# A change to a kernel

A Trainium2 kernel in raw Bass. Each change is traced through the code before it is run; then its result is given, and at the end why.

## The inputs

The reference program's inputs, by name, type and shape:

~~~text
L0_attn_x: float32 [2, 2048, 256]
L0_attn_Wq: float32 [2, 128, 256]
L0_attn_Wk: float32 [128, 256]
L0_attn_Wv: float32 [128, 256]
L0_attn_Wo: float32 [256, 256]
L0_ffn_Wg: float32 [256, 8]
L0_ffn_bg: float32 [8]
L0_ffn_Wt: float32 [256, 1]
L0_ffn_bt: float32 [1]
L0_ffn_W1: float32 [8, 256, 1024]
L0_ffn_b1: float32 [8, 1024]
L0_ffn_W2: float32 [8, 1024, 256]
L0_ffn_b2: float32 [8, 256]
L0_c: float32 [2, 256]
L0_wmod: float32 [256, 1536]
~~~

## The kernel

This version passes the check below. Parts that the changes do not touch are left out, as marked.

~~~python
from contextlib import ExitStack
import concourse.bass as bass
from concourse import mybir
F32 = mybir.dt.float32
F32R = mybir.dt.float32r
ALU = mybir.AluOpType
ACT = mybir.ActivationFunctionType
AX_X = mybir.AxisListType.X
P = 128
B, T, D = 2, 2048, 256
HS, NH = 128, 2
E, FF = 8, 1024
KD = D // P
NT = T // P
TILES = B * NT
FT = FF // P
UNIT = 4
UTOK = UNIT * P
UNITS = TILES // UNIT
QKV = (NH + 2) * HS
ROT = (NH + 1) * HS
SCALE = float(HS) ** -0.5
EPS = 1e-5
XS = 6
PT_SLOTS = 3
NG = E + 1
MAX_THRESHOLD = 0.125
GT = NT // 2
WO_STEPS = 7
G1_STEPS, G2_STEPS = 2, 12
PAIRS = 2
FS = FT // 2
GROUPS = B * E * PAIRS * FS
SLOTS = 4
RING = 5
SPLIT_STEPS = 12
def ok(t):
    return 0 <= t < NT
def groups_of(t):
    return (t + 2) // 2
def blocks_of(t, g):
    return range(2 * g, min(2 * g + 2, t + 1))
def chunks_of(t):
    return t // 4 + 1
def stages_by_kind():
    kinds = {k: [(k, t, 0) for t in range(NT)] for k in ("hT", "qkv", "rope", "rotT", "O", "Y", "gate")}
    kinds.update({k: [(k, s, 0) for s in range(-3, NT + 2)] for k in ("norm", "rstd", "xn")})
    kinds["wo"] = [("wo", 0, 0)]
    kinds.update({k: [(k, half, 0) for half in range(NT // GT)] for k in ("G1", "G2")})
    kinds["normT"] = [("normT", s, 0) for s in range(-2, NT + 3)]
    for k in ("S", "M", "E"):
        kinds[k] = [(k, t, 4 * h + c) for t in range(NT) for h in range(NH) for c in range(chunks_of(t))]
    kinds["N"] = [("N", t, h) for t in range(NT) for h in range(NH)]
    for k in ("T", "PV"):
        kinds[k] = [(k, t, g) for t in range(NT) for g in range(groups_of(t))]
    return kinds
STAGES = stages_by_kind()
AT = {stage: n + 1 for stages in STAGES.values() for n, stage in enumerate(stages)}
TOTAL = {kind: len(stages) for kind, stages in STAGES.items()}
def parts_of(stage):
# ... lines 61 to 63 left out
    if kind == "S":
        was = t if head else t - 1
        after = [("rotT", t, 0, "DVE")]
        if ok(was) and chunk < chunks_of(was):
            after.append(("E", was, (1 - head) * 4 + chunk, "ACT"))
        return [("PE", 1.25 * w + 53 * (chunk == chunks_of(t) - 1), after)]
# ... lines 70 to 122 left out
        before = [("hT", t + 1, 0, "POOL")]
# ... lines 124 to 127 left out
PATIENCE = {
# ... lines 129 to 135 left out
PASS_ON = 220
def order_stages(patience):
# ... lines 138 to 148 left out
    while heads:
        best = None
        for (engine, kind), i in heads.items():
            stage, length, after = queues[engine, kind][i]
            if engine == "PE" and kind in ("T", "normT"):
                bank = f"T{turn % 2}"
            elif engine == "PE" and kind in ("qkv", "Y", "rotT"):
                bank = "M"
            else:
                bank = None
            if bank and last_in[bank]:
                after = after + [(*last_in[bank], reader[last_in[bank][0]])]
            if kind == "T" and engine in ("PE", "ACT") and i >= PT_SLOTS:
                after = after + [(*STAGES["PV"][i - PT_SLOTS], "PE")]
            if any(x not in ends for x in after):
                continue
            start = max([free[engine]] + [ends[x] + (PASS_ON if x[3] != engine else 60) for x in after
                                          if not (engine == "PE" and kind == "T" and x[0] == "PV")])
            rank = (start + patience[engine].get(kind, 0), start)
            if best is None or rank < best[0]:
# ... lines 169 to 179 left out
ORDER, _ = order_stages(PATIENCE)
def turns(kinds, banks):
    bank, before, last = {}, {}, [None] * banks
    for n, stage in enumerate(stage for stage in ORDER["PE"] if stage[0] in kinds):
        bank[stage], before[stage] = n % banks, last[n % banks]
        last[n % banks] = stage
    return bank, before
T_BANK, T_BEFORE = turns(("T", "normT"), 2)
_, M_BEFORE = turns(("qkv", "Y", "rotT"), 1)
def adaln_block(nc, x, wqkvT, woT, wgt, bgt, w1, b1, w2, b2, c, wmod, cos, sin, ident, mask, out):
    xf = x.rearrange("b (t p) d -> p (b t) d", p=P)
    of = out.rearrange("b (t p) d -> p (b t) d", p=P)
    x1_dram = nc.dram_tensor("x1_scratch", [P, TILES, D], F32).ap()
    gT_dram = nc.dram_tensor("gates_scratch", [B, NT * E, P], F32).ap()
    outer = ExitStack()
    with outer:
        def sem(name):
            return outer.enter_context(nc.semaphore(name))
        def psum(name, shape):
            return outer.enter_context(nc.psum_tensor(name, shape, F32))
        def keep(name, shape, dt=F32):
            return outer.enter_context(nc.sbuf_tensor(name, shape, dt))
# ... lines 202 to 204 left out
        m_ps = psum("m_ps", [P, 512])
        h2f = keep("h2f", [P, B, PAIRS, KD, 2 * UTOK])
        w1_raw = keep("w1_raw", [P, 2, KD, 2 * P])
        w2_raw = keep("w2_raw", [P, 2, 2, D])
# ... lines 209 to 249 left out
        pe_prod, pe_down, pe_y = sem("pe_prod"), sem("pe_down"), sem("pe_y")
        act_p1, act_g, act_hi = sem("act_p1"), sem("act_g"), sem("act_hi")
        dve_u2, dve_u3, dve_c22 = sem("dve_u2"), sem("dve_u3"), sem("dve_c22")
        dve_c21, dve_c12, dve_lo = sem("dve_c21"), sem("dve_c12"), sem("dve_lo")
        dve_evict, pool_acc = sem("dve_evict"), sem("pool_acc")
        pe_turn, dve_turn, pool_out = sem("pe_turn"), sem("dve_turn"), sem("pool_out")
        pe_fin, dve_fin, pool_fin, dve_out = sem("pe_fin"), sem("dve_fin"), sem("pool_fin"), sem("dve_out")
        l_x1 = [sem(f"l_x1_{i}") for i in range(4)]
        s_out = [sem(f"s_out{i}") for i in range(4)]
        def load_weights(eng, q):
            e, f = q // FS % E, q % FS
            eng.dma_start(w1_raw[:, q % 2, :, :], w1[e].rearrange("(k p) n -> p k n", p=P)[
                :, :, f * 2 * P:(f + 1) * 2 * P]).then_inc(l_raw[q % 2], 16)
            eng.dma_start(w2_raw[:, q % 2, :, :], w2[e, f * 2 * P:(f + 1) * 2 * P, :].rearrange(
                "(i p) n -> p i n", p=P)).then_inc(l_raw[q % 2], 16)
        def split_weights(pool, q, hi, lo, both):
# ... lines 266 to 268 left out
            if q > 0:
                pool.wait_ge(pool_split, first)
            nc.gpsimd.tensor_tensor(w_sums[:, 0, :], a[:, 0, 1, :], a[:, 1, 1, :], ALU.add).then_inc(pool_split, 1)
            nc.gpsimd.tensor_tensor(w_sums[:, 2, :], a[:, 0, 0, :], a[:, 0, 1, :],
                                    ALU.subtract).then_inc(pool_split, 1)
            nc.gpsimd.tensor_copy(hi[:, 0, :], a[:, 0, 0, :]).then_inc(pool_split, 1)
            nc.gpsimd.tensor_copy(hi[:, 1:3, :], a[:, 1, :, :]).then_inc(pool_split, 1)
            pool.wait_ge(pool_split, first + 1)
            nc.gpsimd.tensor_tensor(w_sums[:, 1, :], w_sums[:, 0, :], a[:, 0, 0, :],
                                    ALU.subtract).then_inc(pool_split, 1)
            nc.gpsimd.tensor_copy(both[:, :, 0, :], w2_raw[:, q % 2, :, :]).then_inc(pool_split, 1)
            pool.wait_ge(pool_split, first + 5)
            nc.gpsimd.tensor_tensor(w_sums[:, 3, :], a[:, 1, 0, :], w_sums[:, 1, :],
                                    ALU.subtract).then_inc(pool_split, 1)
            nc.gpsimd.tensor_tensor(lo[:, 0, :], a[:, 0, 0, :], hi[:, 0, :].bitcast(F32),
                                    ALU.subtract).then_inc(pool_split, 1)
            nc.gpsimd.tensor_tensor(lo[:, 1:3, :], a[:, 1, :, :], hi[:, 1:3, :].bitcast(F32),
                                    ALU.subtract).then_inc(pool_split, 1)
            pool.wait_ge(pool_split, first + 7)
            nc.gpsimd.tensor_copy(hi[:, 3:7, :], w_sums[:]).then_inc(pool_split, 1)
            nc.gpsimd.tensor_tensor(both[:, :, 1, :], w2_raw[:, q % 2, :, :], both[:, :, 0, :].bitcast(F32),
                                    ALU.subtract).then_inc(pool_split, 1)
            pool.wait_ge(pool_split, first + 10)
            nc.gpsimd.tensor_tensor(lo[:, 3:7, :], w_sums[:], hi[:, 3:7, :].bitcast(F32),
                                    ALU.subtract).then_inc(pool_split, 1)
        def wait_alone(eng, *waits):
            waits = [(w, v if isinstance(v, int) else eng.to_reg(v)) for w, v in waits]
            eng.wait_ge(l_ident, 16)
            for w in waits:
                eng.wait_ge(*w)
        attention = ExitStack()
        with attention:
            def sb(name, shape, dt=F32):
                return attention.enter_context(nc.sbuf_tensor(name, shape, dt))
# ... lines 303 to 326 left out
            def h2_cols(b, t):
                return h2f[:, b, t // 8, :, t % 8 * P:(t % 8 + 1) * P]
# ... lines 329 to 338 left out
            def done(sem_, b, kind, t, g=0, times=1, minus=0):
                return (sem_, b * (TOTAL[kind] * times) + AT[kind, t, g] * times - minus)
            def batch_end(eng, b):
                wait_alone(eng, (act_hf, (b + 1) * TOTAL["normT"]),
                           (dve_G2, b * (NT // GT * G2_STEPS) + NT // GT * G2_STEPS),
                           (dve_x1, b * NT + NT))
            attention_block = ExitStack()
            block = attention_block.enter_context(nc.Block())
            def free_after(n):
                return max(t for t in range(NT) if t % XS == n % XS)
# ... lines 349 to 385 left out
            def x_loaded(b, t):
                per = len(range(t % XS, NT, XS))
                return s_x[t % XS], b * (per * 16) + (t // XS + 1) * 16
            @block.tensor
            def _(pe):
# ... lines 391 to 408 left out
                def m_bank_free(b, stage):
                    was = M_BEFORE[stage]
                    if was:
                        reader = {"qkv": act_V, "Y": dve_x1, "rotT": dve_rot}[was[0]]
                        pe.wait_ge(*done(reader, b, *was))
                def t_bank_free(b, stage):
                    was = T_BEFORE[stage]
                    if was:
                        pe.wait_ge(*done(dve_T if was[0] == "T" else act_hf, b, *was))
                for b in range(B):
                    for stage in ORDER["PE"]:
                        kind, t, g = stage
                        if kind == "S":
# ... lines 422 to 425 left out
                            was = t if h else t - 1
                            if ok(was) and chunk < chunks_of(was):
                                pe.wait_ge(*done(act_E, b, "E", was, (1 - h) * 4 + chunk))
                            w = min(512, (t + 1) * P - chunk * 512)
                            keys = slice(chunk * 512, chunk * 512 + w)
                            diag = chunk == chunks_of(t) - 1
                            q1, q2 = (q[:, t % 2, h * P:(h + 1) * P] for q in (q_hi, q_lo))
# ... lines 433 to 449 left out
                        elif kind == "PV":
# ... lines 451 to 460 left out
                            for j in blocks_of(t, g):
                                r = slice((j % 2) * NH * P, (j % 2 + 1) * NH * P)
                                nc.tensor.matmul(o, v_hi[:, j, :], pT_hi[:, slot, r], start=(j == 0), stop=False)
                                nc.tensor.matmul(o, v_hi[:, j, :], pT_lo[:, slot, r], start=False, stop=False)
# ... lines 465 to 602 left out
            def _(dve):
                made = [0]
                def step(ins):
                    made[0] += 1
                    ins.then_inc(s_pre_d, 1)
                    dve.wait_ge(s_pre_d, made[0])
# ... lines 609 to 626 left out
                for b in range(B):
                    nc.vector.tensor_copy(mod_b[:].unsqueeze(1), mod_cols[:, b:b + 1, :, :]).then_inc(s_batch, 1)
                    for kind, t, g in ORDER["DVE"]:
# ... lines 630 to 653 left out
                        elif kind == "gate":
# ... lines 655 to 657 left out
                            nc.vector.tensor_tensor(logits[:, t, :], o_ps[:, NH * P:NH * P + NG], bgt_sb[:],
                                                    ALU.add).then_inc(dve_logits, 1)
                        elif kind == "G1":
                            made = lambda n: dve.wait_ge(*done(dve_G1, b, "G1", t, 0, G1_STEPS, G1_STEPS - n))
                            tiles = slice(t * GT, (t + 1) * GT)
                            dve.wait_ge(*done(dve_logits, b, "gate", t * GT + GT - 1))
                            if t > 0:
# ... lines 665 to 669 left out
                        elif kind == "G2":
                            def step(ins, n):
                                ins.then_inc(dve_G2, 1)
                                dve.wait_ge(*done(dve_G2, b, "G2", t, 0, G2_STEPS, G2_STEPS - n))
# ... lines 674 to 684 left out
                            step(nc.vector.scalar_tensor_tensor(row_b[:], row_a[:], 0.0, row_a[:],
                                                                ALU.is_equal, ALU.add), 10)
                            step(nc.vector.reciprocal(thr_b[:], row_b[:]), 11)
                            nc.vector.tensor_tensor(gates[:, b * NT + t * GT:b * NT + (t + 1) * GT, :], weights[:],
                                                    wide(thr_b), ALU.mult).then_inc(dve_G2, 1)
                        elif kind == "rope":
# ... lines 691 to 698 left out
                            nc.vector.tensor_tensor(turned(rot, 1), turned(rot_c, 1), turned(rot_s, 0),
                                                    ALU.add).then_inc(dve_odd, 1)
                        elif kind == "rotT":
                            dve.wait_ge(*done(act_rot, b, "rotT", t, 0, 2))
# ... lines 703 to 707 left out
                        elif kind == "Y":
# ... lines 709 to 716 left out
                            nc.vector.scalar_tensor_tensor(y0_sb[:], m_ps[:, 0:D], rsums[:, 0:1], x_sb[:, t % XS, :],
                                                           ALU.mult, ALU.add).then_inc(dve_y0, 1)
                            dve.wait_ge(*done(dve_y0, b, "Y", t))
                            if t >= 2:
                                dve.wait_ge(*done(dve_xn, b, "xn", t))
                            dve.wait_ge(s_st[t % 2], b * (NT // 2 * 16) + t // 2 * 16 + 16)
                            nc.vector.scalar_tensor_tensor(x1_sb[:, t % 2, :], m_ps[:, D:2 * D], rsums[:, 1:2],
                                                           y0_sb[:], ALU.mult, ALU.add).then_inc(dve_x1, 1)
                        elif kind == "norm":
                            s = t
# ... lines 727 to 741 left out
                            def step(ins, n):
                                ins.then_inc(dve_wo, 1)
                                dve.wait_ge(*done(dve_wo, b, "wo", 0, 0, WO_STEPS, WO_STEPS - n))
# ... lines 745 to 768 left out
                    batch_end(dve, b)
            @block.gpsimd
            def _(pool):
                pool.wait_ge(l_wqkv, 16)
                nc.gpsimd.tensor_copy(wqkv_hi[:], wqkv_raw).then_inc(s_pre_p, 1)
                pool.wait_ge(s_pre_p, 1)
                nc.gpsimd.tensor_tensor(wqkv_lo[:], wqkv_raw, wqkv_hi[:].bitcast(F32),
                                        ALU.subtract).then_inc(s_pre_p, 1)
                pool.wait_ge(s_pre_p, 2)
                for b in range(B):
                    for kind, t, g in ORDER["POOL"]:
                        if kind == "hT":
                            pool.wait_ge(*done(act_hT, b, "hT", t))
                            nc.gpsimd.tensor_tensor(hT_lo[:], hf[:], hT_hi[:].bitcast(F32),
                                                    ALU.subtract).then_inc(pool_hT, 1)
                        elif kind == "qkv":
                            pool.wait_ge(*done(act_V, b, "qkv", t))
                            nc.gpsimd.tensor_tensor(v_lo[:, t, :], qkv[:, ROT:QKV], v_hi[:, t, :].bitcast(F32),
                                                    ALU.subtract).then_inc(pool_V, 1)
                        elif kind == "rope":
                            half = lambda a: a[:, 0:ROT].rearrange("p (n i) -> p n i", i=HS // 2)
                            if t == 0:
                                pool.wait_ge(l_cos, 16)
# ... lines 792 to 795 left out
                            for to, table, made in ((rot_c, cos_sb, pool_cos), (rot_s, sin_sb, pool_sin)):
                                nc.gpsimd.tensor_tensor(half(to), half(qkv),
                                                        table[:, t:t + 1, :].broadcast_to(
                                                            [P, 2 * (NH + 1), HS // 2]),
                                                        ALU.mult).then_inc(made, 1)
                        elif kind == "norm":
                            wait_alone(pool, done(dve_norm, b, "norm", t))
                            nc.gpsimd.tensor_scalar(var_eps[:], mv[:, :, 1], EPS, None, ALU.add).then_inc(pool_var, 1)
                        elif kind == "rstd":
                            made = lambda n: done(pool_ln, b, "rstd", t, 0, 4, 4 - n)
                            pool.wait_ge(*done(act_rstd, b, "norm", t))
                            nc.gpsimd.tensor_tensor(rs1[:], rs0[:], rs0[:], ALU.mult).then_inc(pool_ln, 1)
                            pool.wait_ge(*made(1))
                            nc.gpsimd.tensor_tensor(rs2[:], rs1[:], var_eps[:], ALU.mult).then_inc(pool_ln, 1)
                            wait_alone(pool, made(2))
                            nc.gpsimd.tensor_scalar(rs3[:], rs2[:], -0.5, 1.5, ALU.mult, ALU.add).then_inc(pool_ln, 1)
                            pool.wait_ge(*made(3))
                            if t > -3:
                                pool.wait_ge(*done(dve_xn, b, "xn", t - 1))
                            nc.gpsimd.tensor_tensor(rstd[:], rs0[:], rs3[:], ALU.mult).then_inc(pool_ln, 1)
                        if b == B - 1 and kind == "rstd" and t in (NT - 2, NT - 1):
                            q = t - (NT - 2)
                            split_weights(pool, q, w1_hi[q], w1_lo[q], w2_both[q])
# ... lines 819 to 821 left out
        with mixture:
            def mx(name, shape, dt=F32):
                return mixture.enter_context(nc.sbuf_tensor(name, shape, dt))
            t_hi = [mx(f"t_hi{i}", [P, 7, UTOK], F32R) for i in range(PAIRS)]
            t_lo = [mx(f"t_lo{i}", [P, 7, UTOK], F32R) for i in range(PAIRS)]
            for i in range(2, SLOTS):
                w1_hi.append(mx(f"w1_hi{i}", [P, 7, P], F32R))
                w1_lo.append(mx(f"w1_lo{i}", [P, 7, P], F32R))
                w2_both.append(mx(f"w2_both{i}", [P, 2, 2, D], F32R))
            h_hi, h_lo = mx("h_hi", [P, RING, UTOK], F32R), mx("h_lo", [P, RING, UTOK], F32R)
            g_sb = mx("g_sb", [P, 2, UTOK])
            p1_u3, u2 = mx("p1_u3", [P, UTOK]), mx("u2", [P, UTOK])
            c_sb = mx("c_sb", [P, 2, UTOK])
            b2_cols = mx("b2_cols", [P, E, KD])
            g_rows = mx("g_rows", [P, 2 * UTOK])
            y_sb = mx("y_sb", [P, 2, KD, UTOK])
            o_sb = mx("o_sb", [P, 2 * D])
            t_sums = mx("t_sums", [P, 4, UTOK])
            slabs = [t_sums[:, 2 * i:2 * i + 2, :].rearrange("p k n -> p (k n)").rearrange(
                "p (t d) -> p t d", d=D) for i in range(2)] + [
# ... lines 842 to 844 left out
            def acc_of(b, p, u):
                return h2f[:, b, p, :, u * UTOK:(u + 1) * UTOK]
            def parts(n):
                return n // (E * PAIRS * FS), n // (PAIRS * FS) % E, n // FS % PAIRS, n % FS
            def slice_of(n):
                return n // (PAIRS * FS) * FS + n % FS
            A11, A12, A22, S1, S2, S3, S4 = range(7)
            B11, B21, B22, T1, T2, T3, T4 = range(7)
            MADE = ("c11", "c22", "c21", "c12")
            USED = ("c11", "c21", "c22", "c12")
            WHERE = {"c11": (0, 0), "c12": (0, 1), "c21": (1, 0), "c22": (1, 1)}
            def made(n, block):
                return n * 4 + MADE.index(block)
            def used(n, block):
                return n * 4 + USED.index(block)
            def adds_before(r, u):
                return 2 * (r - PAIRS * (1 + r // (E * PAIRS))) + u
            LAST = B * E * PAIRS - 1
            TURNS = ([(0, p, i) for p in range(PAIRS) for i in range(FS)]
                     + [(1, p, i) for p in (1, 0) for i in range(FS)])
            PARTIAL_FROM = GROUPS - 7
            TURN_AT = {}
            for k in range(16):
                TURN_AT[PARTIAL_FROM + k - 8 if k >= 8 else (E + 1) * PAIRS * FS + k] = k
            def turn_source(k):
                b, p, i = TURNS[k]
                r = LAST - PAIRS if (b, p) == (1, 1) else (b * E + E - 1) * PAIRS + p
                return b, p, i // 2, i % 2, r
            def slab_of(k):
                b, p, i = TURNS[k]
                v = (b * PAIRS + p) * 2 + i // 2
                return v, slabs[v % 4].rearrange("p t d -> p (t d)")[:, i % 2 * 2 * D:(i % 2 + 1) * 2 * D]
            with nc.Block() as block:
                @block.sync
                def _(sp):
                    sp.dma_start(b2_cols[:], b2.rearrange("e (k p) -> p e k", p=P), allow_slow_non_contiguous=True).then_inc(l_b2, 16)
                    def load_gates(r):
                        b, e, p = parts(r * FS)[0:3]
                        if r > 0:
                            sp.wait_ge(dve_evict, r * 4)
                        sp.dma_start(g_rows[:].rearrange("p (t n) -> p t n", n=P),
                                     gT_dram[b].rearrange("(t e) n -> e t n", e=E)[
                                         e, p * 2 * UNIT:(p + 1) * 2 * UNIT, :].partition_broadcast(
                                             P)).then_inc(l_g, 16)
                    def load_x1(v):
                        sp.dma_start(slabs[v % 4], x1_dram[:, v * UNIT:(v + 1) * UNIT, :]).then_inc(l_x1[v % 4], 16)
                    def store(v):
                        sp.wait_ge(pool_out, 2 * v + 2 if v < 4 else 2 * v + 6)
                        sp.dma_start(of[:, v * UNIT:(v + 1) * UNIT, :], slabs[v % 4]).then_inc(s_out[v % 4], 16)
                    def store_then_load(v):
                        store(v)
                        sp.wait_ge(s_out[v % 4], 16)
                        load_x1(v + 4)
                    for q in range(2, B * E * FS):
                        if q == FS:
# ... lines 900 to 903 left out
                            load_gates(0)
                        if q >= 6 and q % FS == 2:
                            load_gates((q - 6) // FS * 2 + 1)
                        sp.wait_ge(pool_split, (q - 1) * SPLIT_STEPS)
                        load_weights(sp, q)
                        if q >= 9 and q % FS == 1:
                            load_gates((q - 9) // FS * 2 + 2)
                        if q == E * FS + 5:
# ... lines 912 to 920 left out
                        if q in (E * FS + 10, E * FS + 11):
                            store_then_load(q - E * FS - 8)
                    for r in (LAST - 1, LAST):
                        load_gates(r)
                    for v in (4, 5):
# ... lines 926 to 934 left out
                def _(pe):
                    def product(n, bank, a, b_, start, stop):
                        p, slot = parts(n)[2], slice_of(n) % SLOTS
                        hi, lo = w1_hi[slot][:, a, :], w1_lo[slot][:, a, :]
                        nc.tensor.matmul(bank, hi, t_hi[p][:, b_, :], start=start, stop=False, skip_group_check=True)
                        nc.tensor.matmul(bank, hi, t_lo[p][:, b_, :], start=False, stop=False, skip_group_check=True)
                        nc.tensor.matmul(bank, lo, t_hi[p][:, b_, :], start=False, stop=stop,
                                         skip_group_check=True).then_inc(pe_prod, 1)
                    def tokens_ready(n, b_):
                        b, e, p, f = parts(n)
                        if e > 0 or f > 0:
                            return
                        if b == 0 and p == 0:
                            if b_ in (B11, B21, B22):
                                pe.wait_ge(t_raw, (B11, B21, B22).index(b_) + 1)
                            else:
                                pe.wait_ge(t_low, (T2, T3, T1, T4).index(b_) + 1)
                        else:
                            pe.wait_ge(pool_tlo, (2 * b + p) * 3)
                            pe.wait_ge(dve_tlo, (2 * b + p) * 4)
                    def down(n, name):
                        b, e, p, fs = parts(n)
                        f, u = WHERE[name]
                        slot, ring = slice_of(n) % SLOTS, made(n, name) % RING
                        first = fs == 0 and name in ("c11", "c22")
                        last = fs == FS - 1 and name in ("c21", "c12")
                        before = n // FS - 1
                        pe.wait_ge(dve_lo, made(n, name) + 1)
                        for k in range(KD):
                            if first and before >= 0:
                                pe.wait_ge(dve_evict, before * 4 + u * 2 + k + 1)
                            elif first and u == 1:
                                pe.wait_ge(dve_gT, 1)
                            w_hi, w_lo = (w2_both[slot][:, f, i, k * P:(k + 1) * P] for i in range(2))
# ... lines 969 to 971 left out
                            done_ = nc.tensor.matmul(o, w_hi, h_lo[:, ring, :], start=False, stop=last,
                                                     skip_group_check=True)
                            if last and k == 0:
                                done_.then_inc(pe_y, 1)
                        done_.then_inc(pe_down, 1)
                    def turned(source, bank, tiles, made_by):
                        for i, t in enumerate(tiles):
                            for k in range(KD):
                                last = nc.tensor.transpose(bank[:, i * D + k * P:i * D + (k + 1) * P],
                                                           source[:, k, t * P:(t + 1) * P], ident_sb[:])
                        last.then_inc(made_by, 1)
                    def turn(n):
                        k = TURN_AT[n]
                        b, p, u, half, r = turn_source(k)
                        pe.wait_ge(dve_u2, min(n + 1, GROUPS))
                        pe.wait_ge(pool_acc, adds_before(r, u) + 1)
                        turned(acc_of(b, p, u), bank_b, (2 * half, 2 * half + 1), pe_turn)
                    for b in range(B):
                        last = nc.tensor.transpose(m_ps[:, b * P:(b + 1) * P],
# ... lines 991 to 993 left out
                    for n in range(GROUPS + 1):
# ... lines 995 to 1037 left out
                        else:
                            pe.wait_ge(dve_evict, LAST * 4 + 2)
                            for i, bank in enumerate((bank_a, bank_g)):
                                if i == 0:
                                    pe.wait_ge(act_hi, made(GROUPS - 1, "c11") + 1)
                                else:
                                    pe.wait_ge(dve_c21, GROUPS)
                                turned(y_sb[:, 0, :, :], bank, (2 * i, 2 * i + 1), pe_fin)
                        if n > 0:
                            down(n - 1, "c12")
                    pe.wait_ge(dve_evict, LAST * 4 + 4)
                    pe.wait_ge(dve_c12, GROUPS)
                    turned(y_sb[:, 1, :, :], bank_h, (0, 1), pe_fin)
                    pe.wait_ge(dve_turn, len(TURNS))
                    turned(y_sb[:, 1, :, :], bank_b, (2, 3), pe_fin)
                @block.scalar
                def _(act):
                    h = h2f[:, 0, 0, :, :]
                    nc.scalar.activation(t_hi[0][:, B11, :], h[:, 0, 0:UTOK], ACT.Copy).then_inc(t_cast, 1)
                    nc.scalar.activation(t_hi[0][:, B21:B22 + 1, :], h[:, 1, :].rearrange("p (u n) -> p u n", u=2),
                                         ACT.Copy).then_inc(t_cast, 1)
# ... lines 1059 to 1062 left out
                    def hidden(n, name, source):
                        e, f = parts(n)[1], 2 * parts(n)[3] + WHERE[name][0]
                        m = made(n, name)
                        bias = b1_cols[:, e * FT + f:e * FT + f + 1]
                        if m >= 2:
                            act.wait_ge(dve_lo, m - 1)
                        nc.scalar.activation(g_sb[:, m % 2, :], source, ACT.Gelu_apprx_tanh, bias=bias).then_inc(act_g, 1)
                        if m >= RING:
                            before = m - RING
                            act.wait_ge(pe_down, used(before // 4, MADE[before % 4]) + 1)
                        nc.scalar.activation(h_hi[:, m % RING, :], source, ACT.Gelu_apprx_tanh, bias=bias).then_inc(act_hi, 1)
                    def cast_tokens(n):
                        b, e, p, f = parts(n + FS)
                        if n + FS >= GROUPS or e > 0 or f == FS - 1:
                            return
                        k = 2 * b + p - 1
                        x = h2f[:, b, p, :, :]
                        if f == 0:
                            if b > 0:
                                act.wait_ge(pe_prod, 7 * (n + FS - E * PAIRS * FS + (E - 1) * PAIRS * FS + FS))
                            nc.scalar.activation(t_hi[p][:, B11, :], x[:, 0, 0:UTOK], ACT.Copy).then_inc(act_traw, 1)
                            nc.scalar.activation(t_hi[p][:, B21:B22 + 1, :], x[:, 1, :].rearrange(
                                "p (u n) -> p u n", u=2), ACT.Copy).then_inc(act_traw, 1)
                        else:
                            for i, part in enumerate((T1, T3) if f == 1 else (T2, T4)):
                                act.wait_ge(dve_tsum, k * 4 + 2 * f + i - 1)
                                nc.scalar.activation(t_hi[p][:, part, :], t_sums[:, part - T1, :],
                                                     ACT.Copy).then_inc(act_tsum, 1)
                    for n in range(GROUPS):
                        b, e, p, f = parts(n)
                        act.wait_ge(pe_prod, 7 * n + 1)
                        if n > 0:
                            act.wait_ge(dve_c22, n)
                        nc.scalar.activation(p1_u3[:], bank_a, ACT.Copy).then_inc(act_p1, 1)
                        cast_tokens(n)
                        act.wait_ge(pe_prod, 7 * n + 3)
                        hidden(n, "c11", bank_a)
                        act.wait_ge(dve_c22, n + 1)
                        hidden(n, "c22", c_sb[:, 0, :])
                        act.wait_ge(dve_c21, n + 1)
                        hidden(n, "c21", c_sb[:, 1, :])
                        act.wait_ge(dve_c12, n + 1)
                        hidden(n, "c12", c_sb[:, 0, :])
                @block.vector
                def _(dve):
                    h = h2f[:, 0, 0, :, :]
                    t_f32 = lambda part: t_sums[:, part - T1, :]
                    nc.vector.tensor_tensor(t_f32(T1), h[:, 0, UTOK:2 * UTOK], h[:, 0, 0:UTOK],
                                            ALU.subtract).then_inc(t_sum, 1)
                    dve.wait_ge(t_sum, 1)
                    nc.vector.tensor_tensor(t_f32(T2), h[:, 1, UTOK:2 * UTOK], t_f32(T1),
                                            ALU.subtract).then_inc(t_sum, 1)
                    nc.vector.tensor_tensor(t_f32(T3), h[:, 1, UTOK:2 * UTOK], h[:, 0, UTOK:2 * UTOK],
                                            ALU.subtract).then_inc(t_sum, 1)
                    dve.wait_ge(t_sum, 2)
                    nc.vector.tensor_tensor(t_f32(T4), h[:, 1, 0:UTOK], t_f32(T2),
                                            ALU.subtract).then_inc(t_sum, 1)
                    dve.wait_ge(t_sum, 4)
                    for i, part in enumerate((T2, T3, T1, T4)):
                        dve.wait_ge(t_cast, 3 + i)
                        nc.vector.tensor_tensor(t_lo[0][:, part, :], t_f32(part), t_hi[0][:, part, :].bitcast(F32),
                                                ALU.subtract).then_inc(t_low, 1)
                    dve.wait_ge(pe_gT, 1)
                    nc.vector.tensor_copy(o_sb[:, 0:B * P], m_ps[:, 0:B * P]).then_inc(dve_gT, 1)
                    def low(n, name):
                        m = made(n, name)
                        dve.wait_ge(act_g, m + 1)
                        dve.wait_ge(act_hi, m + 1)
                        nc.vector.tensor_tensor(h_lo[:, m % RING, :], g_sb[:, m % 2, :], h_hi[:, m % RING, :].bitcast(F32),
                                                ALU.subtract).then_inc(dve_lo, 1)
                    def evict(n, u):
                        b, e, p, f = parts(n)
                        r = n // FS
                        dve.wait_ge(l_g, (r + 1) * 16)
                        if e > 0:
                            if e > 1:
                                dve.wait_ge(pool_acc, adds_before(r - 1, u) + 1)
                        elif b + p == 0:
                            dve.wait_ge(t_cast, 2)
                            dve.wait_ge(t_raw, 3)
                        else:
                            dve.wait_ge(pool_tlo, (2 * b + p) * 3)
                            dve.wait_ge(act_traw, (2 * b + p) * 2)
                        to = acc_of(b, p, u) if e == 0 else y_sb[:, u, :, :]
                        for k in range(KD):
                            if k == 0:
                                dve.wait_ge(pe_y, r * 2 + u + 1)
                            else:
                                dve.wait_ge(pe_down, used(n, "c21" if u == 0 else "c12") + 1)
                            nc.vector.scalar_tensor_tensor(to[:, k, :], y_banks[u][k], b2_cols[:, e, k:k + 1],
                                                           g_rows[:, u * UTOK:(u + 1) * UTOK], ALU.add,
                                                           ALU.mult).then_inc(dve_evict, 1)
                    def scaled(to, bank, b, done_):
                        nc.vector.tensor_tensor(to.rearrange("p (t d) -> p t d", d=D),
                                                bank.rearrange("p (t d) -> p t d", d=D),
                                                out_gates[:, b:b + 1, D:2 * D].broadcast_to([P, 2, D]),
                                                ALU.mult).then_inc(done_, 1)
                    def turn(n):
                        k = TURN_AT[n]
                        dve.wait_ge(pe_turn, k + 1)
                        if k == 0:
                            dve.wait_ge(s_gT, 16)
                        else:
                            dve.wait_ge(pool_out, k)
                        scaled(o_sb[:], bank_b, TURNS[k][0], dve_turn)
                    def sum_tokens(n):
                        b, e, p, f = parts(n + FS)
                        if n + FS >= GROUPS or e > 0:
                            return
                        k = 2 * b + p - 1
                        x = h2f[:, b, p, :, :]
                        part_of = lambda part: t_sums[:, part - T1, :]
                        if f > 1:
                            for i, part in enumerate((T1, T3) if f == 2 else (T2, T4)):
                                dve.wait_ge(act_tsum, 4 * k + 2 * (f - 2) + i + 1)
                                nc.vector.tensor_tensor(t_lo[p][:, part, :], part_of(part),
                                                        t_hi[p][:, part, :].bitcast(F32),
                                                        ALU.subtract).then_inc(dve_tlo, 1)
                            return
                        if f == 0:
                            if k == 0:
                                dve.wait_ge(t_low, 4)
                            else:
                                dve.wait_ge(dve_tlo, 4 * k)
                            nc.vector.tensor_tensor(part_of(T1), x[:, 0, UTOK:2 * UTOK], x[:, 0, 0:UTOK],
                                                    ALU.subtract).then_inc(dve_tsum, 1)
                            nc.vector.tensor_tensor(part_of(T3), x[:, 1, UTOK:2 * UTOK], x[:, 0, UTOK:2 * UTOK],
                                                    ALU.subtract).then_inc(dve_tsum, 1)
                        else:
                            dve.wait_ge(dve_tsum, k * 4 + 1)
                            nc.vector.tensor_tensor(part_of(T2), x[:, 1, UTOK:2 * UTOK], part_of(T1),
                                                    ALU.subtract).then_inc(dve_tsum, 1)
                            dve.wait_ge(dve_tsum, k * 4 + 3)
                            nc.vector.tensor_tensor(part_of(T4), x[:, 1, 0:UTOK], part_of(T2),
                                                    ALU.subtract).then_inc(dve_tsum, 1)
                    dve.wait_ge(l_b2, 16)
                    for n in range(GROUPS + 1):
                        ups = n < GROUPS
                        ends = n % FS == 0 and n > 0
                        if 0 < n <= GROUPS:
                            low(n - 1, "c12")
                        if ups:
                            dve.wait_ge(act_p1, n + 1)
                            dve.wait_ge(pe_prod, 7 * n + 2)
                            if n > 0:
                                dve.wait_ge(dve_c12, n)
                            nc.vector.tensor_tensor(u2[:], bank_b, p1_u3[:], ALU.add).then_inc(dve_u2, 1)
                        if n > 1 and n % FS == 1:
                            evict(n - 2, 1)
                        if n % FS != 1:
                            sum_tokens(n)
                        if ups:
                            dve.wait_ge(dve_u2, n + 1)
                            dve.wait_ge(pe_prod, 7 * n + 4)
                            nc.vector.tensor_tensor(p1_u3[:], bank_g, u2[:], ALU.add).then_inc(dve_u3, 1)
                            low(n, "c11")
                            dve.wait_ge(dve_u3, n + 1)
                            dve.wait_ge(pe_prod, 7 * n + 5)
                            if n > 0:
                                dve.wait_ge(act_hi, made(n - 1, "c12") + 1)
                            nc.vector.tensor_tensor(c_sb[:, 0, :], bank_h, p1_u3[:], ALU.add).then_inc(dve_c22, 1)
                            dve.wait_ge(pe_prod, 7 * n + 6)
                            if n > 0:
                                dve.wait_ge(act_hi, made(n - 1, "c21") + 1)
                            nc.vector.tensor_tensor(c_sb[:, 1, :], bank_g, u2[:], ALU.add).then_inc(dve_c21, 1)
                        if ends:
                            evict(n - 1, 0)
                        if ups and n in TURN_AT:
                            turn(n)
                        if n % FS == 1:
                            sum_tokens(n)
                        if ups:
                            dve.wait_ge(pe_prod, 7 * n + 7)
                            dve.wait_ge(act_hi, made(n, "c22") + 1)
                            nc.vector.tensor_tensor(c_sb[:, 0, :], bank_h, u2[:], ALU.add).then_inc(dve_c12, 1)
                        if ups:
                            low(n, "c22")
                            low(n, "c21")
                    turn(GROUPS)
                    dve.wait_ge(dve_c22, GROUPS)
                    dve.wait_ge(dve_c12, GROUPS)
                    for i, (to, bank) in enumerate(((p1_u3[:], bank_a), (u2[:], bank_g))):
                        dve.wait_ge(pe_fin, i + 1)
                        scaled(to, bank, B - 1, dve_fin)
                    evict(GROUPS - 1, 1)
                    dve.wait_ge(dve_lo, 4 * GROUPS)
                    for i, (to, bank) in enumerate(((g_sb[:, 0, :], bank_h), (g_sb[:, 1, :], bank_b))):
                        dve.wait_ge(pe_fin, i + 3)
                        scaled(to, bank, B - 1, dve_fin)
                    dve.wait_ge(dve_fin, 4)
                    dve.wait_ge(pool_out, len(TURNS))
                    tile = slabs[3].rearrange("p t d -> p (t d)")[:, 2 * D:4 * D]
                    nc.vector.tensor_tensor(tile, tile, g_sb[:, 1, :], ALU.add).then_inc(dve_out, 1)
                @block.gpsimd
                def _(pool):
                    h = h2f[:, 0, 0, :, :]
                    for i, (part, k, u) in enumerate(((B11, 0, 0), (B21, 1, 0), (B22, 1, 1))):
                        pool.wait_ge(t_cast, 1 if part == B11 else 2)
                        nc.gpsimd.tensor_tensor(t_lo[0][:, part, :], h[:, k, u * UTOK:(u + 1) * UTOK],
                                                t_hi[0][:, part, :].bitcast(F32), ALU.subtract).then_inc(t_raw, 1)
                    def tokens(b, p):
                        x = h2f[:, b, p, :, :]
                        k = 2 * b + p - 1
                        hi, lo = t_hi[p], t_lo[p]
                        for i, (part, source) in enumerate(((B11, x[:, 0:1, 0:UTOK]), (B21, x[:, 1:2, 0:UTOK]),
                                                            (B22, x[:, 1:2, UTOK:2 * UTOK]))):
                            pool.wait_ge(act_traw, 2 * k + min(i, 1) + 1)
                            nc.gpsimd.tensor_tensor(lo[:, part:part + 1, :], source,
                                                    hi[:, part:part + 1, :].bitcast(F32),
                                                    ALU.subtract).then_inc(pool_tlo, 1)
                    def split(q):
                        if q >= SLOTS:
                            before = q - SLOTS
                            n = before // FS * (PAIRS * FS) + FS + before % FS
                            pool.wait_ge(pe_down, 4 * (n + 1))
                        split_weights(pool, q, w1_hi[q % SLOTS], w1_lo[q % SLOTS], w2_both[q % SLOTS])
                    def add(r):
                        b, e, p = parts(r * FS)[0:3]
                        if e == 0 or r == LAST:
                            return
                        for u in range(2):
                            acc = acc_of(b, p, u)
                            pool.wait_ge(dve_evict, r * 4 + u * 2 + 2)
                            if e > 1:
                                pool.wait_ge(pool_acc, adds_before(r - PAIRS, u) + 1)
                            for k in range(KD):
                                for half in (slice(0, UTOK // 2), slice(UTOK // 2, UTOK)):
                                    last = nc.gpsimd.tensor_tensor(acc[:, k, half], acc[:, k, half],
                                                                   y_sb[:, u, k, half], ALU.add)
                            last.then_inc(pool_acc, 1)
                    def turn(k):
                        v, tile = slab_of(k)
                        pool.wait_ge(dve_turn, k + 1)
                        pool.wait_ge(l_x1[v % 4], (v // 4 + 1) * 16)
                        nc.gpsimd.tensor_tensor(tile, tile, o_sb[:], ALU.add).then_inc(pool_out, 1)
                    split(2)
                    split(3)
                    for n in range(GROUPS + 1):
                        if n == PARTIAL_FROM:
                            add((n - 2) // FS)
                        j, i = divmod(n - 6, PAIRS * FS)
                        if n >= 6 and i < FS and j * FS + FS + i < B * E * FS:
                            split(j * FS + FS + i)
                        for b, p in ((0, 1), (1, 0), (1, 1)):
                            if n == (b * E * PAIRS + p - 1) * FS:
                                tokens(b, p)
                        if n > 1 and n % FS == 1 and n != PARTIAL_FROM:
                            add((n - 2) // FS)
                        if n in TURN_AT:
                            turn(TURN_AT[n])
                    for i, source in enumerate((p1_u3[:], u2[:], g_sb[:, 0, :])):
                        tile = slabs[2 + i // 2].rearrange("p t d -> p (t d)")[:, i % 2 * 2 * D:(i % 2 + 1) * 2 * D]
                        pool.wait_ge(dve_fin, i + 1)
                        pool.wait_ge(pool_out, len(TURNS))
                        nc.gpsimd.tensor_tensor(tile, tile, source, ALU.add).then_inc(pool_fin, 1)
def kernel(L0_attn_x, L0_attn_Wq, L0_attn_Wk, L0_attn_Wv, L0_attn_Wo, L0_ffn_Wg, L0_ffn_bg, L0_ffn_Wt, L0_ffn_bt,
           L0_ffn_W1, L0_ffn_b1, L0_ffn_W2, L0_ffn_b2, L0_c, L0_wmod):
    import numpy as np
    import concourse.bacc as bacc
    from concourse.bass_utils import run_bass_kernel_spmd
    A = np.asarray
    order = np.r_[0:HS:2, 1:HS:2]
    heads = [A(L0_attn_Wq)[0][order], A(L0_attn_Wq)[1][order], A(L0_attn_Wk)[order], A(L0_attn_Wv)]
    theta = np.float32(10000.0) ** (np.float32(-2.0) * np.arange(0, HS, 2, dtype=np.float32) / np.float32(HS))
    angles = np.arange(T, dtype=np.float32)[:, None] * theta.astype(np.float32)[None, :]
    rows = np.arange(P)
    mask = np.where(rows[None, :] > rows[:, None], np.float32(-2.0 ** 127), np.float32(0))
    arrays = {
        "x": A(L0_attn_x),
        "wqkvT": np.concatenate(heads, axis=0).T,
        "woT": A(L0_attn_Wo).T,
        "wgt": np.concatenate([A(L0_ffn_Wg), A(L0_ffn_Wt)], axis=1),
        "bgt": np.concatenate([A(L0_ffn_bg), A(L0_ffn_bt)]),
        "w1": A(L0_ffn_W1),
        "b1": A(L0_ffn_b1).reshape(E * FT, P).T,
        "w2": A(L0_ffn_W2),
        "b2": A(L0_ffn_b2),
        "c": A(L0_c).reshape(B, KD, P).transpose(2, 1, 0),
        "wmod": A(L0_wmod),
        "cos": np.cos(angles.astype(np.float64)).astype(np.float32),
        "sin": np.sin(angles.astype(np.float64)).astype(np.float32),
        "ident": np.eye(P, dtype=np.float32),
        "mask": mask.astype(np.float32),
    }
    arrays = {f"{n}_dram": np.ascontiguousarray(a) for n, a in arrays.items()}
    nc = bacc.Bacc("TRN2", target_bir_lowering=False, num_devices=1)
    args = [nc.dram_tensor(n, a.shape, mybir.dt.from_np(a.dtype), kind="ExternalInput").ap()
            for n, a in arrays.items()]
    args.append(nc.dram_tensor("out_dram", (B, T, D), F32, kind="ExternalOutput").ap())
    adaln_block(nc, *args)
    r = run_bass_kernel_spmd(nc, [arrays], core_ids=[0])
    return r.results[0]["out_dram"]
~~~

## The check

Each version is built for the chip and then run in the instruction-level simulator with its race detector on. The run must end, and the outputs must be finite and agree with the reference within bounds. A version can fail by a data race, a semaphore race, a deadlock, NaN or inf, wrong values, a read of memory that it has not written, or a refusal by the build. The simulator fills memory that was never written with NaN and refuses most reads of bytes that still belong to an earlier tile.

## Change 1, to the kernel above

~~~diff
--- before.py
+++ after.py
@@ -1135,8 +1135,8 @@
                         r = n // FS
                         dve.wait_ge(l_g, (r + 1) * 16)
                         if e > 0:
-                            if e > 1:
-                                dve.wait_ge(pool_acc, adds_before(r - 1, u) + 1)
+                            if adds_before(r, u) > 1:
+                                dve.wait_ge(pool_acc, adds_before(r, u) - 1)
                         elif b + p == 0:
                             dve.wait_ge(t_cast, 2)
                             dve.wait_ge(t_raw, 3)
@@ -1285,11 +1285,7 @@
                             pool.wait_ge(dve_evict, r * 4 + u * 2 + 2)
                             if e > 1:
                                 pool.wait_ge(pool_acc, adds_before(r - PAIRS, u) + 1)
-                            for k in range(KD):
-                                for half in (slice(0, UTOK // 2), slice(UTOK // 2, UTOK)):
-                                    last = nc.gpsimd.tensor_tensor(acc[:, k, half], acc[:, k, half],
-                                                                   y_sb[:, u, k, half], ALU.add)
-                            last.then_inc(pool_acc, 1)
+                            nc.gpsimd.tensor_tensor(acc, acc, y_sb[:, u, :, :], ALU.add).then_inc(pool_acc, 1)
                     def turn(k):
                         v, tile = slab_of(k)
                         pool.wait_ge(dve_turn, k + 1)
@@ -1306,8 +1302,10 @@
                         for b, p in ((0, 1), (1, 0), (1, 1)):
                             if n == (b * E * PAIRS + p - 1) * FS:
                                 tokens(b, p)
-                        if n > 1 and n % FS == 1 and n != PARTIAL_FROM:
-                            add((n - 2) // FS)
+                        if n > 2 and n % FS == 2 and n < PARTIAL_FROM:
+                            add((n - 3) // FS)
+                        if n == PARTIAL_FROM + FS:
+                            add(LAST - 1)
                         if n in TURN_AT:
                             turn(TURN_AT[n])
                     for i, source in enumerate((p1_u3[:], u2[:], g_sb[:, 0, :])):
~~~

### Trace

1. The diff, hunk by hunk.
 - Hunk 1, DVE `evict`: the wait before the `y_sb` write changes from `if e > 1` with `adds_before(r - 1, u) + 1` to `if adds_before(r, u) > 1` with `adds_before(r, u) - 1`. It touches `pool_acc` and `y_sb`.
 - Hunk 2, Pool `add`: four `tensor_tensor` pieces with one increment become one `tensor_tensor` over `acc` and `y_sb[:, u, :, :]`, still one increment of `pool_acc`.
 - Hunk 3, Pool main loop: `add` moves from `n % FS == 1` to `n % FS == 2` for `n < PARTIAL_FROM`, and `add(LAST - 1)` gets its own place at `PARTIAL_FROM + FS`. This changes the order of `add` against `split` and `turn`.

2. Constants: FS = 4, PAIRS = 2, E = 8, GROUPS = 128, LAST = 31, PARTIAL_FROM = 121. `adds_before(r, u) = 2 * (r - 2 * (1 + r // 16)) + u`. Values: r=2 gives u, r=3 gives 2+u, r=15 gives 26+u, r=18 gives 28+u, r=30 gives 52+u, r=31 gives 54+u.

3. Does hunk 1 name the right increment? For e > 1, r and r-1 lie in the same batch, so `adds_before(r - 1, u) + 1` equals `adds_before(r, u) - 1`, and nothing changes. The cases with e = 1 are new.
 - r=2: the values 0 and 1 are not above 1, so there is no wait. Nothing has written or read `y_sb` before, since r=0 and r=1 evict into `acc`.
 - r=3: the wait is for 1+u. Add(2, u) raises `pool_acc` to 1+u, so this is exactly the reader of `y_sb[:, u]`.
 - r=18: the wait is for 27+u. Add(15, u) raises it to 27+u, and r=16 and r=17 never write `y_sb`. This also names the last reader.
 The new condition covers every write to `y_sb` that has an earlier reader.

4. Is every r still added once, in order? The general branch fires at n=6 (`add(0)`, which returns), 10 (`add(1)`, returns), 14 (r=2), 18 (r=3), and so on to 66 (r=15), 70 and 74 (r=16, 17, return), 78 (r=18), up to 118 (115 // 4 = 28). At n=122 the condition `n < PARTIAL_FROM` is false. At n=121 the untouched `if n == PARTIAL_FROM` gives 119 // 4 = 29. At n=125 comes `add(30)`. `r == LAST` is never added, as before. So the sequence 2..15, 18..30 is complete and increasing, and the numbering of `adds_before` holds.

5. Hunk 2, the operand. `acc` is `h2f[:, b, p, :, u*512:(u+1)*512]`, shape [128, 2, 512] with free steps 1024 and 1; `y_sb[:, u, :, :]` is [128, 2, 512]. The shapes match, both are fp32 in SBUF, and the partitions come from dim 0. Input and output are the identical pattern, element on element, so no shifted overlap exists. The old four pieces (k = 0, 1 by two halves) covered the same 1024 columns. The Trainium skill warns that consecutive GpSimd instructions are no barrier between Q7 cores; with one instruction carrying its own increment, the count covers the whole addition.

6. Does `add` read finished data? `pool.wait_ge(dve_evict, r * 4 + u * 2 + 2)` stays: evict gives two increments per (r, u), so for r=2, u=0 the value is 10, reached at the k=1 write of `to`. The running sum in `acc` from r-2 is covered by `pool.wait_ge(pool_acc, adds_before(r - PAIRS, u) + 1)` when e > 1. For e = 1 the earlier write is evict with e = 0, a smaller `dve_evict` value. Both inputs are settled.

7. Does moving `add` close a cycle? Splits run at n-6 ≡ 0..3 mod 8. Odd r (n=18, 26, ...) still follows the split at n=17, so its place relative to splits is unchanged. Even r up to 28 now follows one more split.
 First trip: at n=14 Pool does `split(8)`, then `add(2)`. `split(8)` has before=4, n=12, and waits `pe_down` >= 52, so group 12 must be through PE. The DVE first needs `add(2)` in evict(15, 0) at its iteration 16, for which `pool_acc` >= 1. Group 12's last down comes at the end of PE iteration 13 and needs `dve_lo` from `low(12, "c12")` at DVE iteration 13. Iteration 13 precedes 16, so there is no cycle here.
 The weights for q=8 are loaded after `load_gates(1)`, which needs `dve_evict` >= 4, long met. The gates for r=3 are loaded at q=10, after the q=9 load, whose wait is `pool_split` >= 96 (splits 0 to 7); it needs `dve_evict` >= 12, reached by evict(11, 1) at DVE n=13, which waits on no add.

8. Middle trip, around the batch change. `tokens(1, 0)` runs at n=60 and `tokens(1, 1)` at n=64. `add(14)` goes from 61 to 62, behind `split(32)`; that split needs before=28, n=60, `pe_down` >= 244. Evict r=15, u=0 is at DVE n=64 and needs 25, from add(14, 0). Group 60 is finished at iteration 61, so the order is sound. `add(15)` at n=66 stays behind `split(35)` at n=65 and `tokens(1, 1)`.
 PE `turn` for k=0 at n=72 needs `pool_acc` >= 25, for k=4 >= 27; both come from adds before n=72.

9. Turns beside adds. At n=78 Pool now does `split(40)` (before=36, group 76, `pe_down` >= 308), `add(18)`, `turn(6)`; formerly `add(18)` stood before `turn(5)`. Pool `turn(5)` needs `dve_turn` >= 6, given at DVE n=77 after evict(75, 1), whose waits are for 28, from add(15, 1). PE turn(5) needs 27 or 28 only. So `turn(5)` does not need `add(18)`. Evict(79, 0) at DVE n=80 needs 29 from add(18, 0), after group 76. No loop forms.

10. Last trips. n=118: `split(60)` (before=56, group 116, `pe_down` >= 468), then `add(28)`; evict r=29, u=0 at DVE n=120 needs 49, which is add(28, 0). n=121: `add(29)`, `split(63)`, `turn(8)`, as before; PE turn k=8 needs 51, given by add(29, 0). n=125: `add(30)` then `turn(12)`, the same order as before; PE k=12 needs 53. Evict r=31, u=0 needs 53 = add(30, 0), and u=1 needs 54. All are supplied, and the counts never exceed the total of 54.

11. Could another reader have leaned on the earlier add? `acc` is read after the additions by PE `turn`, which waits on `pool_acc` explicitly; `y_sb` is rewritten only by `evict`, covered in step 3. PE's final transposes wait on `dve_evict`. The definitions of `slabs[2]` and `slabs[3]`, and sync lines 912 to 920, are left out; no printed line ties them to the moment of an add.

12. Is `pool_acc` ambiguous as a semaphore? Pool alone increments it, one per addition, issued in r, u order; the Trainium skill states that GPSIMD is strict FIFO per Q7 and that an instruction completes when all eight cores are done. No clear exists. The change removes nothing from the wait set.

13. Weighing: the riskiest access is the DVE write of `y_sb` for r=3, since `add(2)` now stands behind `split(8)`; it is closed by `dve.wait_ge(pool_acc, adds_before(r, u) - 1)` with the value 1+u. No deadlock, missing add or illegal operand appeared. A pass is forecast, with small doubt from the unseen lines.

Verdict before the run: it passes the check (chance of passing: 92 in 100).

### Result

The version passed the check. It also gave the right result on a Trainium2 chip.

## Why change 1 passed

A near version failed with a data race:

~~~text
RaceCondition: Single-core race (core 0)
WRITE(y_sb) without proper synchronization with prior op READ(y_sb) which is Pool instruction #460, but this WRITE is only synchronized with Pool instructions through #459.
Prior Instruction I-24180 :  PL TensorTensor wait:S[dve_evict]>=10 out=[dt.float32@h2f_set:[[8192, 128], [1024, 2], [1, 512]]] in=[dt.float32@h2f_set:[[8192, 128], [1024, 2], [1, 512]], dt.float32@y_sb_set:[[2048, 128], [1, 1024]]] op=AluOpType.add  update:S[pool_acc]++1
[cut]
~~~

From that version to this one:

~~~diff
--- before.py
+++ after.py
@@ -1136,6 +1136,6 @@
                         dve.wait_ge(l_g, (r + 1) * 16)
                         if e > 0:
-                            if e > 1:
-                                dve.wait_ge(pool_acc, adds_before(r - 1, u) + 1)
+                            if adds_before(r, u) > 1:
+                                dve.wait_ge(pool_acc, adds_before(r, u) - 1)
                         elif b + p == 0:
                             dve.wait_ge(t_cast, 2)
~~~

The fragile place is the DVE write of `y_sb` for r=3, the first with e=1 that follows a reader. This change moves `add(2)` from n=13 to n=14, behind `split(8)`. The line that keeps it right is `dve.wait_ge(pool_acc, adds_before(r, u) - 1)`: for r=3 it waits for 1+u, the value that add(2, u) sets.

The near version differs only there. Its `if e > 1` gives r=3 no wait on `pool_acc`. The message names a READ of `y_sb` with `wait:S[dve_evict]>=10`, which is r=2, u=0 (2*4+0+2). The WRITE is not named; from the code it is likely evict(15, 0). It is synchronized through #459, while the read is #460, likely the instruction after the last of `split(8)`.

In the earlier kernel the same missing wait was likely covered indirectly. `add(2)` stood before `split(8)`, and the DVE at n=16 first waits `pe_prod` >= 114, products of group 16 that use the weights of q=8. The PE wait on that split is left out. Moving the add removed that cover.

The rule comes from message and code: a rewrite by another engine must be ordered after the last reader, by a wait on a count that includes it or through another wait that covers it. Near version on a chip: not run.

The trace in hindsight. The forecast was right. Step 3 decided it: r=3 waits for 1+u, which add(2, u) supplies, and step 13 named the same access as the riskiest.

Recounted: `pe_down` 52, 244, 308 and 468; `pool_acc` 25, 29, 49, 51, 53 and 54; 28+26 additions make 54; the `add` places n=14, 66, 78, 118, 121 and 125.

Step 3 lists r=2, 3 and 18 but does not list r=19, also e=1; step 9 gives its value, 29, from add(18, 0). The trace did not say what ordered r=3 before the change.

Step 11 leaned on left-out lines for `slabs` and part of the sync queue. The pass settles that doubt for the simulator, and the chip run gave the right result.

To carry over. When an instruction that reads a buffer is moved later on its queue, check that every rewrite of that buffer by another engine waits, itself or through another wait, on a count that includes this read. Include the first iterations that a condition such as `if e > 1` exempts, since an earlier order may have covered them only through another wait.
